# PSUM bank assignment and hand-shaking for the side products that run between the attention heads

A Trainium2 kernel in raw Bass, reviewed for correctness before it was run.

## The reference

~~~python
import numpy as np
import jax
import jax.numpy as jnp
def _softmax(x, axis=-1):
    return jax.nn.softmax(x, axis=axis)
def _gelu(x):
    return jax.nn.gelu(x, approximate=True)
def _silu(x):
    return jax.nn.silu(x)
def _sigmoid(x):
    return jax.nn.sigmoid(x)
def _layernorm(x, axis=-1, eps=1e-05):
    m = jnp.mean(x, axis=axis, keepdims=True)
    v = jnp.var(x, axis=axis, keepdims=True)
    return (x - m) / jnp.sqrt(v + eps)
def _scatter_add(tgt, idx, src, axis=0):
    return tgt.at[idx].add(src)
def _segment_sum(src, seg, n):
    return jax.ops.segment_sum(src, seg, n)
kernel_name = 'mk_gps_d1_gnn_r8_a7daae'
def setup_inputs(seed: int=0):
    np.random.seed(seed)
    _w = jnp.asarray
    def _rec_inputs():
        import jax
        import jax.numpy as jnp
        _gk = jax.random.key(seed)
        x = -0.0001126 + 1 * jax.random.normal(jax.random.fold_in(_gk, 1), (1250, 768), jnp.float32)
        src = jax.random.randint(jax.random.fold_in(_gk, 2), (20000,), 0, 1250, jnp.int32)
        dst = jax.random.randint(jax.random.fold_in(_gk, 3), (20000,), 0, 1250, jnp.int32)
        _o = jnp.argsort(dst, stable=True)
        src = src[_o]
        dst = dst[_o]
        return (x, src, dst)
    x, src, dst = _rec_inputs()
    def _L0_gnn_setup():
        import jax, jax.numpy as jnp
        import numpy as np
        N = 1250
        E = 20000
        D = 768
        H1, C1 = (4, 192)
        H2, C2 = (2, 96)
        EPS = 1e-05
        NEG_SLOPE = 0.2
        def layer_norm(x, g, b):
            mu = x.mean(-1, keepdims=True)
            var = ((x - mu) ** 2).mean(-1, keepdims=True)
            return (x - mu) * jax.lax.rsqrt(var + EPS) * g + b
        def gat_conv(x, src, dst, W, a_src, a_dst, bias, H, C, n):
            h = (x @ W).reshape(n, H, C)
            s_src = (h * a_src).sum(-1)
            s_dst = (h * a_dst).sum(-1)
            e = jax.nn.leaky_relu(s_src[src] + s_dst[dst], NEG_SLOPE)
            emax = jax.ops.segment_max(e, dst, num_segments=n)
            ee = jnp.exp(e - emax[dst])
            denom = jax.ops.segment_sum(ee, dst, num_segments=n)
            alpha = ee / denom[dst]
            out = jax.ops.segment_sum(alpha[:, :, None] * h[src], dst, num_segments=n)
            return out.reshape(n, H * C) + bias
        key = jax.random.key(seed)
        ks = jax.random.split(key, 16)
        sd = 1.0 / np.sqrt(D)
        inp = {'x': jax.random.normal(ks[0], (N, D), jnp.float32), 'edge_index': jax.random.randint(ks[1], (2, E), 0, N, jnp.int64), 'norm_g': jnp.ones((D,), jnp.float32), 'norm_b': jnp.zeros((D,), jnp.float32), 'W1': jax.random.normal(ks[2], (D, H1 * C1), jnp.float32) * sd, 'a_src1': jax.random.normal(ks[3], (H1, C1), jnp.float32) * sd, 'a_dst1': jax.random.normal(ks[4], (H1, C1), jnp.float32) * sd, 'b1': jnp.zeros((H1 * C1,), jnp.float32), 'W2': jax.random.normal(ks[5], (H1 * C1, H2 * C2), jnp.float32) * sd, 'a_src2': jax.random.normal(ks[6], (H2, C2), jnp.float32) * sd, 'a_dst2': jax.random.normal(ks[7], (H2, C2), jnp.float32) * sd, 'b2': jnp.zeros((H2 * C2,), jnp.float32), 'Wu': jax.random.normal(ks[8], (D + H2 * C2, D), jnp.float32) / np.sqrt(D + H2 * C2), 'bu': jnp.zeros((D,), jnp.float32)}
        return inp
    _L0_gnn_all = _L0_gnn_setup()
    _L0_gnn_in = {k: v for k, v in _L0_gnn_all.items() if k in ('norm_g', 'norm_b', 'W1', 'a_src1', 'a_dst1', 'b1', 'W2', 'a_src2', 'a_dst2', 'b2', 'Wu', 'bu')}
    del _L0_gnn_all
    def _L0_mix_setup():
        import jax, jax.numpy as jnp
        import numpy as np
        NUM_HEADS = 12
        def _reference_tuple_inner(x, w_qkv, w_proj, b_proj):
            B, S, E = x.shape
            H = NUM_HEADS
            D = E // H
            qkv = (x @ w_qkv).reshape(B, S, 3, H, D).transpose(2, 0, 3, 1, 4)
            q, k, v = (qkv[0], qkv[1], qkv[2])
            q = jax.nn.elu(q) + 1.0
            k = jax.nn.elu(k) + 1.0
            kv = jnp.einsum('bhsd,bhse->bhde', k, v)
            k_sum = jnp.sum(k, axis=-2)
            z = 1.0 / jnp.einsum('bhsd,bhd->bhs', q, k_sum)
            out = jnp.einsum('bhsd,bhde->bhse', q, kv) * z[..., None]
            out = out.transpose(0, 2, 1, 3).reshape(B, S, E)
            out = out @ w_proj + b_proj
            return (out, kv)
        key = jax.random.key(seed)
        k1, k2, k3 = jax.random.split(key, 3)
        B, S, E = (8, 512, 768)
        x = jax.random.normal(k1, (B, S, E), dtype=jnp.float32)
        w_qkv = jax.random.normal(k2, (E, 3 * E), dtype=jnp.float32) * 0.02
        w_proj = jax.random.normal(k3, (E, E), dtype=jnp.float32) * 0.02
        b_proj = jnp.zeros((E,), dtype=jnp.float32)
        return {'x': x, 'w_qkv': w_qkv, 'w_proj': w_proj, 'b_proj': b_proj}
    _L0_mix_all = _L0_mix_setup()
    _L0_mix_in = {k: v for k, v in _L0_mix_all.items() if k in ('w_qkv', 'w_proj', 'b_proj')}
    del _L0_mix_all
    def _L0_ffn_setup():
        import jax, jax.numpy as jnp
        import numpy as np
        B, S, D = (4, 1024, 768)
        E = 8
        H = 768
        HS = 384
        TOPK_ROUTED = 2
        key = jax.random.key(seed)
        ks = jax.random.split(key, 10)
        w = lambda k, shape: jax.random.normal(k, shape, dtype=jnp.float32) * 0.02
        return {'x': jax.random.normal(ks[0], (B, S, D), dtype=jnp.float32), 'router_w': w(ks[1], (D, E)), 'w_gate': w(ks[2], (E, D, H)), 'w_up': w(ks[3], (E, D, H)), 'w_down': w(ks[4], (E, H, D)), 'ws_gate': w(ks[5], (D, HS)), 'ws_up': w(ks[6], (D, HS)), 'ws_down': w(ks[7], (HS, D)), 'sg_w': w(ks[8], (D, 1)), 'sg_b': jnp.zeros((1,), jnp.float32)}
    _L0_ffn_all = _L0_ffn_setup()
    _L0_ffn_in = {k: v for k, v in _L0_ffn_all.items() if k in ('router_w', 'w_gate', 'w_up', 'w_down', 'ws_gate', 'ws_up', 'ws_down', 'sg_w', 'sg_b')}
    del _L0_ffn_all
    return {'x': x, 'src': src, 'dst': dst, 'L0_gnn_norm_g': _L0_gnn_in['norm_g'], 'L0_gnn_norm_b': _L0_gnn_in['norm_b'], 'L0_gnn_W1': _L0_gnn_in['W1'], 'L0_gnn_a_src1': _L0_gnn_in['a_src1'], 'L0_gnn_a_dst1': _L0_gnn_in['a_dst1'], 'L0_gnn_b1': _L0_gnn_in['b1'], 'L0_gnn_W2': _L0_gnn_in['W2'], 'L0_gnn_a_src2': _L0_gnn_in['a_src2'], 'L0_gnn_a_dst2': _L0_gnn_in['a_dst2'], 'L0_gnn_b2': _L0_gnn_in['b2'], 'L0_gnn_Wu': _L0_gnn_in['Wu'], 'L0_gnn_bu': _L0_gnn_in['bu'], 'L0_mix_w_qkv': _L0_mix_in['w_qkv'], 'L0_mix_w_proj': _L0_mix_in['w_proj'], 'L0_mix_b_proj': _L0_mix_in['b_proj'], 'L0_ffn_router_w': _L0_ffn_in['router_w'], 'L0_ffn_w_gate': _L0_ffn_in['w_gate'], 'L0_ffn_w_up': _L0_ffn_in['w_up'], 'L0_ffn_w_down': _L0_ffn_in['w_down'], 'L0_ffn_ws_gate': _L0_ffn_in['ws_gate'], 'L0_ffn_ws_up': _L0_ffn_in['ws_up'], 'L0_ffn_ws_down': _L0_ffn_in['ws_down'], 'L0_ffn_sg_w': _L0_ffn_in['sg_w'], 'L0_ffn_sg_b': _L0_ffn_in['sg_b']}
def reference(x, src, dst, L0_gnn_norm_g, L0_gnn_norm_b, L0_gnn_W1, L0_gnn_a_src1, L0_gnn_a_dst1, L0_gnn_b1, L0_gnn_W2, L0_gnn_a_src2, L0_gnn_a_dst2, L0_gnn_b2, L0_gnn_Wu, L0_gnn_bu, L0_mix_w_qkv, L0_mix_w_proj, L0_mix_b_proj, L0_ffn_router_w, L0_ffn_w_gate, L0_ffn_w_up, L0_ffn_w_down, L0_ffn_ws_gate, L0_ffn_ws_up, L0_ffn_ws_down, L0_ffn_sg_w, L0_ffn_sg_b):
    import jax
    import jax.numpy as jnp
    def _L0_gnn_ref(x, edge_index, norm_g, norm_b, W1, a_src1, a_dst1, b1, W2, a_src2, a_dst2, b2, Wu, bu):
        import jax, jax.numpy as jnp
        import numpy as np
        N = 1250
        E = 20000
        D = 768
        H1, C1 = (4, 192)
        H2, C2 = (2, 96)
        EPS = 1e-05
        NEG_SLOPE = 0.2
        def layer_norm(x, g, b):
            mu = x.mean(-1, keepdims=True)
            var = ((x - mu) ** 2).mean(-1, keepdims=True)
            return (x - mu) * jax.lax.rsqrt(var + EPS) * g + b
        def gat_conv(x, src, dst, W, a_src, a_dst, bias, H, C, n):
            h = (x @ W).reshape(n, H, C)
            s_src = (h * a_src).sum(-1)
            s_dst = (h * a_dst).sum(-1)
            e = jax.nn.leaky_relu(s_src[src] + s_dst[dst], NEG_SLOPE)
            emax = jax.ops.segment_max(e, dst, num_segments=n)
            ee = jnp.exp(e - emax[dst])
            denom = jax.ops.segment_sum(ee, dst, num_segments=n)
            alpha = ee / denom[dst]
            out = jax.ops.segment_sum(alpha[:, :, None] * h[src], dst, num_segments=n)
            return out.reshape(n, H * C) + bias
        loops = jnp.arange(N, dtype=edge_index.dtype)
        src = jnp.concatenate([edge_index[0], loops])
        dst = jnp.concatenate([edge_index[1], loops])
        x_norm = layer_norm(x, norm_g, norm_b)
        out1 = gat_conv(x_norm, src, dst, W1, a_src1, a_dst1, b1, H1, C1, N)
        out2 = gat_conv(out1, src, dst, W2, a_src2, a_dst2, b2, H2, C2, N)
        combined = jnp.concatenate([x, out2], axis=-1)
        return combined @ Wu + bu
    def _L0_mix_ref(x, w_qkv, w_proj, b_proj):
        import jax, jax.numpy as jnp
        import numpy as np
        NUM_HEADS = 12
        def _reference_tuple_inner(x, w_qkv, w_proj, b_proj):
            B, S, E = x.shape
            H = NUM_HEADS
            D = E // H
            qkv = (x @ w_qkv).reshape(B, S, 3, H, D).transpose(2, 0, 3, 1, 4)
            q, k, v = (qkv[0], qkv[1], qkv[2])
            q = jax.nn.elu(q) + 1.0
            k = jax.nn.elu(k) + 1.0
            kv = jnp.einsum('bhsd,bhse->bhde', k, v)
            k_sum = jnp.sum(k, axis=-2)
            z = 1.0 / jnp.einsum('bhsd,bhd->bhs', q, k_sum)
            out = jnp.einsum('bhsd,bhde->bhse', q, kv) * z[..., None]
            out = out.transpose(0, 2, 1, 3).reshape(B, S, E)
            out = out @ w_proj + b_proj
            return (out, kv)
        return _reference_tuple_inner(x, w_qkv, w_proj, b_proj)[0]
    def _L0_ffn_ref(x, router_w, w_gate, w_up, w_down, ws_gate, ws_up, ws_down, sg_w, sg_b):
        import jax, jax.numpy as jnp
        import numpy as np
        B, S, D = (4, 1024, 768)
        E = 8
        H = 768
        HS = 384
        TOPK_ROUTED = 2
        probs = jax.nn.softmax(x @ router_w, axis=-1)
        gates, idx = jax.lax.top_k(probs, TOPK_ROUTED)
        gates = gates / jnp.sum(gates, axis=-1, keepdims=True)
        n_exp = router_w.shape[1]
        dense_g = jnp.sum(jax.nn.one_hot(idx, n_exp, dtype=x.dtype) * gates[..., None], axis=-2)
        g = jax.nn.silu(jnp.einsum('bsd,edh->bseh', x, w_gate))
        u = jnp.einsum('bsd,edh->bseh', x, w_up)
        expert_out = jnp.einsum('bseh,ehd->bsed', g * u, w_down)
        routed = jnp.einsum('bse,bsed->bsd', dense_g, expert_out)
        shared = jax.nn.silu(x @ ws_gate) * (x @ ws_up) @ ws_down
        alpha = jax.nn.sigmoid(x @ sg_w + sg_b)
        return alpha * shared + (1.0 - alpha) * routed
    edge_index = jnp.stack([src, dst])
    xn = _layernorm(x, axis=-1)
    x = x + _L0_gnn_ref(xn, edge_index, L0_gnn_norm_g, L0_gnn_norm_b, L0_gnn_W1, L0_gnn_a_src1, L0_gnn_a_dst1, L0_gnn_b1, L0_gnn_W2, L0_gnn_a_src2, L0_gnn_a_dst2, L0_gnn_b2, L0_gnn_Wu, L0_gnn_bu) + _L0_mix_ref(xn[None], L0_mix_w_qkv, L0_mix_w_proj, L0_mix_b_proj)[0]
    x = x + _L0_ffn_ref(_layernorm(x, axis=-1)[None], L0_ffn_router_w, L0_ffn_w_gate, L0_ffn_w_up, L0_ffn_w_down, L0_ffn_ws_gate, L0_ffn_ws_up, L0_ffn_ws_down, L0_ffn_sg_w, L0_ffn_sg_b)[0]
    return x
_drawn_inputs = setup_inputs
def setup_inputs(seed=0):
    import zlib
    import numpy as np
    out = dict(_drawn_inputs(seed))
    spreads = {'L0_gnn_norm_g': (1.0, 0.6),
     'L0_gnn_norm_b': (0.0, 0.1),
     'L0_gnn_b1': (0.0, 0.1),
     'L0_gnn_b2': (0.0, 0.1),
     'L0_gnn_bu': (0.0, 0.1),
     'L0_mix_b_proj': (0.0, 0.1)}
    factors = {'L0_gnn_a_src1': 4.553,
     'L0_gnn_a_dst1': 8.0,
     'L0_gnn_a_src2': 8.0,
     'L0_gnn_a_dst2': 8.0,
     'L0_mix_w_qkv': 8.0,
     'L0_mix_w_proj': 8.0,
     'L0_ffn_sg_w': 6.052}
    for name, (base, spread) in spreads.items():
        noise = np.random.default_rng([zlib.crc32(name.encode()), seed]).standard_normal(out[name].shape)
        drawn = base * np.exp(spread * noise) if base else spread * noise
        out[name] = jnp.asarray(drawn.astype(out[name].dtype))
    for name, factor in factors.items():
        out[name] = (out[name] * factor).astype(out[name].dtype)
    return out
~~~

## The kernel before

This version failed with a data race:

~~~text
PsumBankConflict: PSUM bank conflict (core 0): DVE READ(bank6) and the earlier PE WRITE(bank6) both use PSUM bank 6, partitions 0-31, and nothing orders them: the earlier instruction is PE instruction #1553 and engine DVE is only synchronized with PE instructions through #1547. Two engines may not access one 2048-byte PSUM bank within the same 32-partition quadrant at the same time, reads included and whether or not their bytes overlap (here partitions 0-124 on PE and 0-124 on DVE): the bank is one single-ported RAM per partition and the hardware does not arbitrate. On trn2 the NEFF runs to completion and NRT reports TRAINIUM_NC_ERROR_TYPE_PSUM_COLLISION (NRT_EXEC_COMPLETED_WITH_ERR, code 1004), a colliding read can return corrupted data and a colliding Activation or DVE write is mostly dropped; measured for every pairing of a PE write, an Activation read or write and a DVE read or write in one block, clean across quadrants and across banks. Order the two with a semaphore wait, or put them on different banks. (neuron-cc's scheduler fences such pairs, in a pass concourse does not run; Tile serializes the accesses to each PSUM bank.)
Prior Instruction I-3172 :  PE Matmult out=[dt.float32@bank6_set+192:[[512, 125], [1, 192]]] in=[dt.float32@arena_set+50572:[[52900, 128], [1, 192]], dt.float32@arena_set+30257:[[52900, 128], [1, 125]]] start_tensor_calc=False stop_tensor_calc=True tile_size=(128, 128) tile_position=(0, 0)  update:S[side_psum]++1
[cut]
~~~

Parts that the change does not touch are left out, as marked.

~~~python
from contextlib import ExitStack
import concourse.bass as bass
from concourse import mybir
F32 = mybir.dt.float32
BF16 = mybir.dt.bfloat16
F16 = mybir.dt.float16
I32 = mybir.dt.int32
U32 = mybir.dt.uint32
U16 = mybir.dt.uint16
ALU = mybir.AluOpType
ACT = mybir.ActivationFunctionType
AX = mybir.AxisListType
P = 128
EPS = 1e-5
SLOPE = 0.2
MASKED = -1.0e30
ARENA = 52900
SMALL = 3456
class Chain:
    def __init__(self, eng, sem):
        self.eng, self.sem, self.n = eng, sem, 0
    def __call__(self, ins):
        ins.then_inc(self.sem, 1)
        self.n += 1
        return ins
    def wait(self, but=0):
        if self.n > but:
            self.eng.wait_ge(self.sem, self.n - but)
def gps_layer(nc, x, src, dst, norm_g, norm_b, W1, a_src1, a_dst1, b1, W2, a_src2, a_dst2, b2, Wu, bu,
              w_qkv, w_proj, b_proj, router_w, w_gate, w_up, w_down, ws_gate, ws_up, ws_down, sg_w, sg_b,
              out):
    N, D = x.shape
    KD = D // P
    NT = 10
    T = N // NT
    E = src.shape[0]
    EC = E // T
    H1, C1 = a_src1.shape
    H2, C2 = a_src2.shape
    NQ = D // C2
    VW = H2 * (C2 + 1) + 2 * H2
    DG = 3
    G = -(-N // DG)
    NBK = NT * DG
    CW = DG * G
    NCH = (E + NBK * (P - 1)) // P
    NCH += NCH % 2
    NE = router_w.shape[1]
    HS = ws_gate.shape[1]
    NTM = (2 * N + NE * (P - 1)) // P
    assert T * NT == N and T * EC == E and T <= P and G <= 512 and NTM % 2 == 1
    assert C1 == 2 * C2 and H1 * C1 == D and NCH == 186
    with ExitStack() as ctx:
        def sem(name):
            return ctx.enter_context(nc.semaphore(name))
        arena = ctx.enter_context(nc.sbuf_tensor("arena", [P, ARENA], F32))
        ps = [ctx.enter_context(nc.psum_tensor(f"bank{i}", [P, 512], F32)) for i in range(8)]
        def words(off, n, dt=F32):
            v = arena[:, off:off + n]
            return v if dt == F32 else v.bitcast(dt)
        def region(at, size):
            pos = [SMALL + at]
            def take(n, dt=F32):
                w = n if dt in (F32, I32, U32) else (n + 1) // 2
                v = words(pos[0], w, dt)
                pos[0] += w
                assert pos[0] <= SMALL + at + size and pos[0] <= ARENA, (at, size, pos)
                return v
            return take
        small = region(-SMALL, SMALL)
        ident = small(P)
# ... lines 72 to 108 left out
        def scratch(name, shape, dt):
            return nc.dram_tensor(name, shape, dt, kind="Internal").ap()
# ... lines 111 to 116 left out
        XS, KBUF = 20246, 15472
# ... lines 118 to 151 left out
        RC = 16
        RJ = EC // RC
        TC = 8
        NTB = EC // TC
# ... lines 156 to 167 left out
        QN = 2 * T
        NG = NT // 2
# ... lines 170 to 174 left out
        OB = 6
# ... lines 176 to 188 left out
        NPT = 3
# ... lines 190 to 197 left out
        FW = 192
        NF = NT * D // FW
        wchunk = take(2 * KD * FW).rearrange("p (b k n) -> p b k n", b=2, k=KD)
        NX = 4
        xrow = take(NX * FW).rearrange("p (b n) -> p b n", b=NX)
        take = region(MASK, V12 - MASK)
        out2 = take(NT * H2 * C2).rearrange("p (t h c) -> p t h c", t=NT, h=H2)
# ... lines 205 to 208 left out
        HG = HS + NE + 1
        KS = HS // P
# ... lines 211 to 215 left out
        WBO = END - 3 * KD * D
# ... lines 217 to 222 left out
        WB = [SMALL + WBO, SMALL]
# ... lines 224 to 230 left out
        def expert_cols(i, at, k, c, n):
            return arena[:, bass.ds(at + ((i * KD + k) * D + c), n)]
        route = region(P - SMALL, D + G)
        lg = route(NT * 9).rearrange("p (t e) -> p t e", t=NT)
# ... lines 235 to 261 left out
        rowsplit = [(0, T // 5 * 5 - 5), (T - 5, 5)]
        def rows_dma(q, to, frm, s):
            for a, n in rowsplit:
                q.dma_start(to[a:a + n], frm[a:a + n]).then_inc(s, 16)
        s_const = sem("const_ready")
        s_rowz = sem("rows_cleared")
# ... lines 268 to 319 left out
        s_bias = sem("bias_copied")
        s_w12s = sem("w12_scaled")
        s_h1p = sem("h1_psum")
        s_h1 = sem("h1_copied")
        s_s1 = sem("scores1_ready")
        s_qps = sem("q_psum")
        s_qexp = sem("q_exp")
        s_qfeat = sem("q_feature")
        s_mixps = sem("mix_psum")
        s_mixn = sem("mix_normalised")
        s_mixTp = sem("mixT_psum")
        s_mixT = sem("mixT_copied")
        s_ohb = sem("chunk_onehots")
        s_cps = sem("chunk_psum")
        s_acc = sem("chunk_counted")
        s_cf = sem("counts_as_float")
        s_mskT = sem("mask_psum")
        s_mask = sem("mask_ready")
        s_xrow = [sem(f"x_block_in{b}") for b in range(NX)]
        s_mst = [sem(f"mixed_block_out{b}") for b in range(NX)]
        s_f = sem("side_psum")
        s_fe = sem("side_taken")
        s_score = sem("scores2_ready")
        s_dst = sem("dst_rows")
        s_big = sem("largest_done")
        s_rowps = sem("row_psum")
        s_row = sem("row_copied")
        s_rowout = sem("rows_out")
        s_srow = sem("score_row_in")
        s_ab = sem("dst_rows_in")
        s_u = sem("head_u")
        s_t = sem("head_t")
        s_e = sem("head_exp")
        s_pt = sem("head_p")
        s_ptused = sem("head_p_used")
        s_hout = sem("head_out")
        s_o2p = sem("out2T_psum")
        s_o2 = sem("out2T_copied")
        s_o2ones = sem("out2T_ones")
        s_wub = sem("wub_in")
        s_fin = sem("gnn_psum")
        s_fin_taken = sem("gnn_taken")
        s_dve = sem("dve_step")
        s_act = sem("act_step")
        s_pool = sem("pool_step")
        ROWSETS = [("s", 0, H1)] + [("ab", H1 + H2 + 2 * n, 2) for n in range(H1)] + [("s", H1, H2)] \
            + [("ab", H1 + H2 + 2 * n, 2) for n in range(H1, H1 + H2)]
        AB = [1, 2, 3, 4, 6, 7]
        S2 = 5
        PIECES = [(0, 4), (4, 4), (8, 2)]
        def side_mask(st):
            return 1 if st >= 2 else 0
        SIDE_START1 = 12
        def side_layer1(h, st):
            return ((3, 1, 1, 1, 1, 0, 0, 0, 0, 0) if h < 2 else (2, 1, 1, 1, 1, 0, 0, 0, 0, 0) if h == 2 else (0,) * NT)[st]
        SIDE_START2 = 14
        def side_layer2(h, st):
            return ((2, 2, 2, 1, 1, 1, 1, 1, 1, 1) if h == 0 else (1, 0, 1, 0, 1, 0, 1, 0, 1, 0))[st]
        SIDE_END = 8
        assert sum(side_mask(s) for s in range(NT)) + SIDE_START1 + sum(side_layer1(h, s) for h in range(H1) for s in range(NT)) == NF
        SIDE2 = [side_layer2(h, s) for h in range(H2) for s in range(NT)]
        assert SIDE_START2 + sum(SIDE2) + SIDE_END == NF, SIDE2
        s_ws = sem("shared_weights_in")
        s_wsd = sem("shared_down_in")
        s_sgb = sem("sg_bias_in")
        s_xf = sem("xf_ready")
        s_lg = sem("logits_copied")
        s_picked = sem("picked")
        s_epre = sem("slot_psum")
        s_et = sem("tile_expert")
        s_sloti = sem("row_slots")
        s_rows = sem("rows_scattered")
        s_exin = sem("softmax_in")
        s_exout = sem("softmax_exp")
        s_sgp = sem("shared_gate_psum")
        s_sup = sem("shared_up_psum")
        s_ssil = sem("shared_silu")
        s_sh = sem("shared_h")
        s_shT = sem("shared_hT_psum")
        s_shTs = sem("shared_hT_sb")
        s_sdn = sem("shared_down_psum")
        s_sout = sem("shared_added")
        s_ew = [sem(f"expert_w{i}_in") for i in range(3)]
        s_xg = [sem(f"slot_rows_in{b}") for b in range(2)]
        s_g = sem("gate_psum")
        s_up = sem("up_psum")
        s_slot_xT = sem("slot_xT_psum")
        s_ht = sem("hT_psum")
        s_y = sem("y_psum")
        s_silu = sem("silu_ready")
        s_xTs = sem("slot_xT_sb")
        s_h = sem("h_ready")
        s_hTs = sem("hT_sb")
        s_yd = sem("y_added")
        s_fout = sem("out_rows_written")
        s_padinfo = sem("slot_info_padding")
        s_padout = sem("slot_info_padded")
        s_tokid = sem("token_ids")
        s_gate = sem("gates_ready")
        s_info = sem("slot_info_scattered")
        s_infoin = sem("slot_info_in")
        s_accz = sem("acc_cleared")
        s_accin = sem("out_rows_in")
        s_accout = sem("out_rows_added")
        def over_tiles(eng, tile):
            tile(0, 0)
            tile(1, 1)
            with eng.Fori(1, NTM // 2 - 1) as i:
                tile(2 * i, 0)
                tile(2 * i + 1, 1)
            for j in range(NTM - 3, NTM):
                tile(j, j % 2)
        def first_two(j):
            return isinstance(j, int) and j < 2
        def use(j, b):
            return (j - b) // 2 + 1 if isinstance(j, int) else None
        def wait_use(eng, s, j, b, each, ago=0):
            if isinstance(j, int):
                eng.wait_ge(s, each * ((j - b) // 2 + 1 - ago))
            else:
                eng.wait_ge(s, (j - b) * (each // 2) + each * (1 - ago))
        def ffn_sync(sp):
            sp.wait_ge(s_ptused, NT * (H1 + H2))
            sp.wait_ge(s_fe, 2 * NF)
            sp.dma_start(wsg[:, :, HS:HS + NE], router_w.rearrange("(k p) n -> p k n", p=P)).then_inc(s_ws, 16)
            sp.dma_start(wsg[:, :, HS + NE:HG], sg_w.rearrange("(k p) n -> p k n", p=P),
# ... lines 446 to 512 left out
        def ffn_pe(pe, xf_turn):
# ... lines 514 to 595 left out
            def tile(j, b):
# ... lines 597 to 616 left out
                def h_transposes(i):
                    if last:
                        pe.wait_ge(s_hTs, 2 * j)
                    else:
                        pe.wait_ge(s_xTs, 2 * j + 3 + i)
                    pe.wait_ge(s_h, 2 * j + 1 + i)
# ... lines 623 to 625 left out
                def down(blocks):
                    for k in blocks:
                        for o in range(2):
                            ins = tp.matmul(ps[4 + o][:, 0:384], hT[:, b, k], expert_cols(2, at, k, o * 384, 384),
                                            start=(k == 0), stop=(k == KD - 1))
                    return ins
                pe.wait_ge(s_ew[1], e * 16 + 16)
                if not (isinstance(j, int) and j == 0):
# ... lines 634 to 845 left out
        def _(sp):
# ... lines 847 to 867 left out
            def load_chunk(w, c):
                sp.dma_start(wchunk[:, c % 2], w[:, c * FW:(c + 1) * FW].rearrange("(k p) n -> p k n", p=P)).then_inc(s_wb[c % 2], 16)
            def load_xrow(u):
                t, c = u % NT, u // NT
                rows_dma(sp, xrow[0:T, u % NX], x_rows[:, t, c * FW:(c + 1) * FW], s_xrow[u % NX])
            sp.wait_ge(s_acc, NCH)
            sp.wait_ge(s_mixps, NT)
# ... lines 875 to 878 left out
            for u in range(NF):
                t, c = u % NT, u // NT
                sp.wait_ge(s_fe, u + 1)
                rows_dma(sp, mixed_dram[:, t, c * FW:(c + 1) * FW], xrow[0:T, u % NX], s_mst[u % NX])
                if u + 3 < NF:
                    if u:
# ... lines 885 to 894 left out
            for c in range(NF // NT):
                rows_dma(sp, x2[0:T, :, c * FW:(c + 1) * FW], mixed_dram[:, :, c * FW:(c + 1) * FW], s_x[c])
            for c in range(2, NF // NT):
                sp.wait_ge(s_fe, NF + NT * (c - 1))
                load_chunk(Wu[0:D], c)
            sp.wait_ge(s_big, H1 + H2)
# ... lines 901 to 945 left out
        def _(pe):
# ... lines 947 to 1026 left out
            for t in range(NT):
                for hf in range(2):
                    if t == 0:
                        pe.wait_ge(s_wb[0], 16)
                    else:
                        pe.wait_ge(s_kexp, 2 * (t - 1) + hf + 1)
                    for k in range(KD):
# ... lines 1034 to 1037 left out
                for hf in range(2):
                    if t == 0:
                        pe.wait_ge(s_wb[1], 16)
                    else:
                        pe.wait_ge(s_vsb, 2 * (t - 1) + hf + 1)
                    for k in range(KD):
# ... lines 1044 to 1061 left out
            def w1_turn(h, i):
                g = 4 * h + i
                if g >= 2:
                    pe.wait_ge((s_w1ta, s_w1td)[i % 2], (g - 2) // 2 + 1)
                else:
                    pe.wait_ge(s_w1, 80)
                    pe.wait_ge(s_kexp, 2 * NT)
                c = (2 * h + i // 2) * C2
                for b in range(3):
                    ins = tp.transpose(ps[i % 2][0:C2, b * P:(b + 1) * P], w1[:, 3 * (i % 2) + b, c:c + C2], ident)
                ins.then_inc(s_w1t, 1)
            def w12_product(h, kp):
                g = 3 * h + kp
                if g >= 2:
                    pe.wait_ge((s_w12a, s_w12d)[g % 2], (g - 2) // 2 + 1)
                else:
                    pe.wait_ge(s_vsb, 2 * NT)
                    pe.wait_ge(s_w2a, 3)
                pe.wait_ge(s_w1ta, 2 * h + 2)
                pe.wait_ge(s_w1td, 2 * h + 2)
                for i in range(2):
                    k = 2 * kp + i
                    for f in range(2):
                        ins = tp.matmul(ps[2 + g % 2][:, i * VW:(i + 1) * VW], w1T[0:C2, h % 2, f, k * P:(k + 1) * P],
                                        w2x[0:C2, 2 * h + f, :], start=(f == 0), stop=(f == 1))
                ins.then_inc(s_w12p, 1)
            for i in range(4):
                w1_turn(0, i)
            for h in range(H1):
                for kp in range(3):
                    w12_product(h, kp)
                    count_edges(1)
                    if h + 1 < H1:
                        for i in ((0, 1), (2,), (3,))[kp]:
                            w1_turn(h + 1, i)
                    count_edges(1)
            for q in range(NQ):
                ins = tp.matmul(ps[0][0:T, 0:VW], b1col[0:C2, q:q + 1].to_broadcast([C2, T]), w2x[0:C2, q, :],
                                start=(q == 0), stop=(q == NQ - 1))
            ins.then_inc(s_b1p, 1)
            pe.wait_ge(s_kvx, 1)
            pe.wait_ge(s_w12a, 6)
            pe.wait_ge(s_w12d, 6)
            for k in range(KD):
                for hf in range(2):
                    ins = tp.matmul(ps[4 + hf][0:T, 0:2 * VW], bcol[:, k:k + 1].to_broadcast([P, T]),
                                    w12x[:, k, 2 * hf:2 * hf + 2, :], start=(k == 0), stop=(k == KD - 1))
                ins.then_inc(s_biasp, 1)
            pe.wait_ge(s_b1r, 1)
            for t in range(NT):
                for hf in range(2):
                    q = 2 * t + hf
                    if q >= 4:
                        pe.wait_ge(s_h1, q - 3)
                    for k in range(KD):
                        if q == 0:
                            pe.wait_ge(s_w12s, k + 1)
                        ins = tp.matmul(ps[q % 4][0:T, 0:2 * VW], xnT[:, k, t * T:(t + 1) * T],
                                        w12x[:, k, 2 * hf:2 * hf + 2, :], start=(k == 0), stop=(k == KD - 1))
                        if k == KD - 1:
                            ins.then_inc(s_h1p, 1)
                        if k not in (0, 3):
                            count_edges(1)
            def attend(t):
                pe.wait_ge(s_qfeat, KD * (t // 2 + 1))
                if t:
                    pe.wait_ge(s_mixn, 2 * t)
                else:
                    pe.wait_ge(s_kvx, 1)
                for pr in range(KD):
                    ins = tp.matmul(ps[2 + pr // 3][0:T, (pr % 3) * 130:(pr % 3) * 130 + 130],
                                    qphi[:, (t // 2) % 2, pr, (t % 2) * T:(t % 2 + 1) * T], kvx[:, pr, :], start=True, stop=True)
                ins.then_inc(s_mixps, 1)
            def turn_rows(i, col):
                if i:
                    pe.wait_ge(s_row, i)
                else:
                    pe.wait_ge(s_s1, 1)
                    pe.wait_ge(s_bias, 2)
                tp.transpose(ps[5][0:ROWSETS[i][2] * NT, 0:T], col, ident[0:T, 0:T]).then_inc(s_rowps, 1)
            def turn_mix(t):
                pe.wait_ge(s_mixn, 2 * t + 2)
                for hf in range(2):
                    if t:
                        pe.wait_ge(s_mixT, 2 * (t - 1) + hf + 1)
                    elif hf:
                        pe.wait_ge(s_row, 1)
                    for i in range(3):
                        k = 3 * hf + i
                        ins = tp.transpose(ps[4 + hf][:, i * T:(i + 1) * T], mixrow[0:T, t % 2, k * P:(k + 1) * P], ident[0:T, 0:T])
                    ins.then_inc(s_mixTp, 1)
            pe.wait_ge(s_wq, 16)
            pe.wait_ge(s_h1, 2 * NT)
            for g in range(NG):
                for mb in range(KD):
                    q = KD * g + mb
                    if q >= 2:
                        pe.wait_ge(s_qexp, q - 1)
                    for k in range(KD):
                        ins = tp.matmul(ps[q % 2][:, 0:QN], wq[:, k, mb * P:(mb + 1) * P], xnT[:, k, g * QN:(g + 1) * QN],
                                        start=(k == 0), stop=(k == KD - 1))
                        if k == KD - 1:
                            ins.then_inc(s_qps, 1)
                        if k % 2:
                            count_edges(1)
                    if q == 0:
                        turn_rows(0, s1rows[0:T, 0:H1 * NT])
                    if g:
                        t = 2 * (g - 1) + mb // 3
                        if mb % 3 == 0:
                            attend(t)
                        if mb % 3 == 2:
                            turn_mix(t)
            count_edges(NCH)
            for t in range(NT - 2, NT):
                attend(t)
                turn_mix(t)
            side = [0]
            def side_units(n):
                for _ in range(n):
                    u = side[0]
                    t, c = u % NT, u // NT
                    if t == 0:
                        pe.wait_ge(s_wb[c % 2], 16 * (c // 2 + 2))
                    if u == 0:
                        pe.wait_ge(s_acc, NCH)
                        pe.wait_ge(s_mixT, 2 * NT)
                    if u == NF:
                        pe.wait_ge(s_spill, 32)
                    if u >= 4:
                        pe.wait_ge(s_fe, u - 3)
                    frm = mixT if u < NF else xnT2
                    for k in range(KD):
                        ins = tp.matmul(ps[6 + u // 2 % 2][0:T, u % 2 * FW:(u % 2 + 1) * FW], frm[:, k, t * T:(t + 1) * T], wchunk[:, c % 2, k, :],
                                        start=(k == 0), stop=(k == KD - 1))
                    ins.then_inc(s_f, 1)
                    side[0] = u + 1
            pe.wait_ge(s_qexp, KD * NG)
            pe.wait_ge(s_mixn, 2 * NT)
            pe.wait_ge(s_mixT, 2 * NT)
            for st in range(NT):
                pe.wait_ge(s_cf, st + 1)
                if st >= 2:
                    pe.wait_ge(s_mask, 3 * (st - 1))
                for dt in range(NT):
                    ins = tp.transpose(ps[(st % 2) * 3 + dt // 4][0:T, (dt % 4) * T:(dt % 4 + 1) * T],
                                       tbuf[0:T, st % 2, dt * T:(dt + 1) * T], ident[0:T, 0:T])
                ins.then_inc(s_mskT, 1)
                side_units(side_mask(st))
            pe.wait_ge(s_mask, 3 * NT)
            def heads(H, first, width, values, at, sides, start_units):
                side_units(start_units // 2)
                pe.wait_ge(s_dst, first + 1)
                turn_rows(AB[first], abrows[0:T])
                side_units(start_units - start_units // 2)
                for n in range(first, first + H):
                    for st in range(NT):
                        j = n * NT + st
                        if st == 6 and n + 1 < first + H:
                            pe.wait_ge(s_dst, n + 2)
                            turn_rows(AB[n + 1], abrows[0:T])
                        side_units(sides(n - first, st))
                        pe.wait_ge(s_pt, j + 1)
                        for dt in range(NT):
                            bank, c, per = at(n - first, dt)
                            if st == 0 and c == 0 and n and first == 0:
                                pe.wait_ge(s_hout, NT * (n - 1) + dt + per)
                            ins = tp.matmul(ps[bank][0:T, c * width:(c + 1) * width], ptile[0:T, j % NPT, dt * T:(dt + 1) * T],
                                            values(n - first, st), start=(st == 0 and c == 0), stop=(st == NT - 1 and c == per - 1),
                                            skip_group_check=True)
                        ins.then_inc(s_ptused, 1)
            pe.wait_ge(s_s1, 2)
            heads(H1, 0, VW, lambda h, st: v12[0:T, st, h, :], lambda h, dt: (dt // 2, dt % 2, 2),
                  side_layer1, SIDE_START1)
            pe.wait_ge(s_hout, NT * H1)
            pe.wait_ge(s_score, 1)
            def turn_out(h, i):
                a, m = PIECES[i]
                pe.wait_ge(s_hout, NT * H1 + NT * h + a + m)
                bank = 4 if h == 0 else (0, 1, 4)[i]
                if h == 0 and i:
                    pe.wait_ge(s_o2, i)
                for d in range(m):
                    ins = tp.transpose(ps[bank][0:C2, d * T:(d + 1) * T], out2[0:T, a + d, h, :], ident[0:T, 0:T])
                ins.then_inc(s_o2p, 1)
            def sides2(h, st):
                if h == 1 and 3 <= st < 6:
                    turn_out(0, st - 3)
                return side_layer2(h, st)
            turn_rows(S2, s2rows[0:T])
            pe.wait_ge(s_score, 2)
            heads(H2, H1, C2 + 1,
                  lambda h, st: h2acc[0:T, st, h * (C2 + 1):(h + 1) * (C2 + 1)], lambda h, dt: (2 * h + dt // 5, dt % 5, 5),
# ... lines 1255 to 1261 left out
            pe.wait_ge(s_o2ones, 1)
            pe.wait_ge(s_fe, 2 * NF)
            def gnn_out(t):
                for hf in range(2):
# ... lines 1266 to 1287 left out
        def _(act):
# ... lines 1289 to 1349 left out
            def rows_out(i):
                kind, at, n = ROWSETS[i]
                act.wait_ge(s_rowps, i + 1)
                if i:
                    act.wait_ge(s_rowout, 16 * i)
                sc.activation(rowst[0:n * NT, 0:T], ps[5][0:n * NT, 0:T], ACT.Copy).then_inc(s_row, 1)
                act.wait_ge(s_row, i + 1)
                act.dma_start(rows_dram[at:at + n].rearrange("h (t p) -> (h t) p", t=NT), rowst[0:n * NT, 0:T]).then_inc(s_rowout, 16)
            def score_row(n):
                if n:
                    act.wait_ge(s_big, n)
                act.wait_ge(s_rowout, 16 * (1 if n < H1 else S2 + 1))
                act.dma_start(srowb[0:T], rows_dram[n].partition_broadcast(T)).then_inc(s_srow, 16)
            def dst_rows(n):
# ... lines 1364 to 1419 left out
            def take_out(h, i):
                a, m = PIECES[i]
                act.wait_ge(s_o2p, 3 * h + i + 1)
                sc.activation(out2T[0:C2, h, a * T:(a + m) * T], ps[4 if h == 0 else (0, 1, 4)[i]][0:C2, 0:m * T], ACT.Identity,
                              bias=b2col[0:C2, h:h + 1]).then_inc(s_o2, 1)
            def aside2(h, st):
# ... lines 1426 to 1436 left out
        def _(dve):
# ... lines 1438 to 1466 left out
            def mean_var(lo, hi):
                step.wait()
                for t in range(lo, hi):
                    ins = dv.bn_aggr(mv[0:T, t, :], stats[0:T, t, :])
                return ins
            for t in range(NT):
                if t % 2 == 0:
# ... lines 1474 to 1545 left out
            def w2_columns(i):
                if i == 0:
                    dve.wait_ge(s_w1, 80)
                    for s in range(2):
                        step(dv.tensor_tensor(a2prod[0:C2, :, s], w2x[0:C2, :, 0:2 * C2 + 2].rearrange("p q (h c) -> p q h c", h=H2)[:, :, :, 0:C2],
                                              a2bc[0:C2, 2 * C2 * s:2 * C2 * (s + 1)].rearrange("p (h c) -> p h c", h=H2).unsqueeze(1)
                                              .to_broadcast([C2, NQ, H2, C2]), ALU.mult))
                else:
                    step.wait()
                    dv.tensor_reduce(w2x[0:C2, :, 2 * C2 + 2:VW], a2prod[0:C2].rearrange("p q s h c -> p q (s h) c"), AX.X, ALU.add)\
# ... lines 1556 to 1593 left out
            def chunk_onehots(j):
                if j >= NCH:
                    return
                if j >= 4:
                    dve.wait_ge(s_cps, j - 3)
# ... lines 1599 to 1653 left out
                for hf in range(2):
                    q = 2 * t + hf
                    count_edges(4)
                    dve.wait_ge(s_h1p, q + 1)
                    stt(out=v12[0:T, t, 2 * hf:2 * hf + 2].rearrange("p h n -> p (h n)"), in0=ps[q % 4][0:T, 0:2 * VW],
                        scalar=rstd2[0:T, t:t + 1], in1=bias_bc[0:T, hf * 2 * VW:(hf + 1) * 2 * VW],
                        op0=ALU.mult, op1=ALU.add).then_inc(s_h1, 1)
            dve.wait_ge(s_h1, 2 * NT)
            dv.tensor_copy(s1[0:T], v12[0:T, :, :, C2:2 * C2 + 2:C2 + 1]).then_inc(s_s1, 1)
            dve.wait_ge(s_s1, 1)
            dv.memset(v12[0:T, :, :, C2:2 * C2 + 2:C2 + 1], 1.0).then_inc(s_s1, 1)
            def normalise(t, b):
                if b == 0:
                    dve.wait_ge(s_mixps, t + 1)
                    if t >= 2:
                        dve.wait_ge(s_mixTp, 2 * (t - 1))
                acc = ps[2 + b][0:T, 0:390].rearrange("p (k n) -> p k n", k=3)
                step(dv.reciprocal(rden[0:T, 3 * b:3 * b + 3], acc[:, :, P:P + 2]))
                step.wait()
                dv.tensor_tensor(mixrow[0:T, t % 2, b * 384:(b + 1) * 384].rearrange("p (k d c) -> p k d c", k=3, d=2),
                                 acc[:, :, 0:P].rearrange("p k (d c) -> p k d c", d=2),
                                 rden[0:T, 3 * b:3 * b + 3].unsqueeze(3).to_broadcast([T, 3, 2, 64]), ALU.mult)\
                    .then_inc(s_mixn, 1)
            def query_feature(q):
                g, mb = q // KD, q % KD
                dve.wait_ge(s_qexp, q + 1)
                if g >= 2:
                    dve.wait_ge(s_mixps, 2 * (g - 1))
                stt(out=qphi[:, g % 2, mb], in0=qexp[:, q % 2], scalar=1.0, in1=qrelu[:, q % 2],
                    op0=ALU.min, op1=ALU.add).then_inc(s_qfeat, 1)
            for q in range(KD * NG):
                g, mb = q // KD, q % KD
                count_edges(1)
                if q:
                    query_feature(q - 1)
                if g and mb % 3 == 1:
                    normalise(2 * (g - 1) + mb // 3, 0)
                count_edges(1)
                if g and mb % 3 == 1:
                    normalise(2 * (g - 1) + mb // 3, 1)
                count_edges(1)
            query_feature(KD * NG - 1)
            count_edges(NCH)
            for t in range(NT - 2, NT):
                for b in range(2):
                    normalise(t, b)
            taken = [0]
            def take_sides(n):
                for _ in range(n):
                    u = taken[0]
                    t, c = (u % NF) % NT, (u % NF) // NT
                    dve.wait_ge(s_f, u + 1)
                    if u < NF:
                        dve.wait_ge(s_xrow[u % NX], 32 * (u // NX + 1))
                        o = xrow[0:T, u % NX]
                    else:
                        if t == 0:
                            dve.wait_ge(s_x[c], 64)
                        o = x2[0:T, t, c * FW:(c + 1) * FW]
                    dv.tensor_tensor(o, o, ps[6 + u // 2 % 2][0:T, u % 2 * FW:(u % 2 + 1) * FW], ALU.add).then_inc(s_fe, 1)
                    taken[0] = u + 1
            for st in range(NT):
                dve.wait_ge(s_mskT, st + 1)
                for i, (a, n) in enumerate(PIECES):
                    dv.tensor_scalar(mask[0:T, a:a + n, st * T:(st + 1) * T],
                                     ps[(st % 2) * 3 + i][0:T, 0:n * T].rearrange("p (d m) -> p d m", d=n), 0.0, MASKED,
                                     ALU.is_equal, ALU.mult).then_inc(s_mask, 1)
                if st:
                    take_sides(side_mask(st - 1))
            take_sides(side_mask(NT - 1))
            dve.wait_ge(s_mask, 3 * NT)
            def heads(H, first, score, rows_out, late, start_units, sides):
                def largest(n, dt):
                    if dt == 0:
                        dve.wait_ge(s_srow, 16 * (n + 1))
                    step.wait(but=1)
                    step(dv.tensor_tensor_reduce(junk[0:T, dt % 2], mask[0:T, dt], srowb[0:T], 1.0, -3.0e38,
                                                 ALU.add, ALU.max, smax[0:T, dt:dt + 1]))
                def dst_rows(n):
                    ssrc, sdst = score(n - first)
                    step.wait()
                    dv.tensor_tensor(zt[0:T], smax[0:T], sdst, ALU.add).then_inc(s_big, 1)
                    step(dv.tensor_scalar(s02[0:T, n % 2], ssrc, SLOPE, None, ALU.mult))
                    dve.wait_ge(s_big, n + 1)
                    step(stt(out=mt[0:T], in0=zt[0:T], scalar=SLOPE, in1=zt[0:T], op0=ALU.mult, op1=ALU.max))
                    step.wait()
                    if n:
                        dve.wait_ge(s_rowps, AB[n - 1] + 1)
                    step(dv.tensor_tensor(abrow[0:T, 1], sdst, mt[0:T], ALU.subtract))
                    step.wait()
                    stt(out=abrow[0:T, 0], in0=sdst, scalar=SLOPE, in1=mt[0:T], op0=ALU.mult, op1=ALU.subtract).then_inc(s_dst, 1)
                def weigh(n, st):
                    j = n * NT + st
                    dve.wait_ge(s_e, j + 1)
                    if j >= NPT:
                        dve.wait_ge(s_ptused, j - NPT + 1)
                    stt(out=ptile[0:T, j % NPT], in0=tbuf[0:T, j % 2], scalar=1.0, in1=counts[0:T, st, 0:N],
                        op0=ALU.min, op1=ALU.mult).then_inc(s_pt, 1)
                left = start_units
                for dt in range(NT):
                    largest(first, dt)
                    if dt and left:
                        take_sides(1)
                        left -= 1
                dst_rows(first)
                take_sides(left)
                for n in range(first, first + H):
                    more = n + 1 < first + H
                    ssrc = score(n - first)[0]
                    for st in range(NT):
                        j = n * NT + st
                        dve.wait_ge(s_u, j + 1)
                        if st == 0:
                            dve.wait_ge(s_ab, 32 * (n + 1))
                        if j >= 2:
                            dve.wait_ge(s_pt, j - 1)
                        stt(out=tbuf[0:T, j % 2], in0=abbuf[0:T, n % 2, 1], scalar=ssrc[:, st:st + 1], in1=ubuf[0:T, j % 2],
                            op0=ALU.add, op1=ALU.max).then_inc(s_t, 1)
                        if st == 1 and n > first:
# ... lines 1773 to 1788 left out
            def add_head(n):
# ... lines 1790 to 1796 left out
                for dt in range(NT):
                    stt(out=h2acc[0:T, dt], in0=ps[dt // 2][0:T, (dt % 2) * VW:(dt % 2 + 1) * VW], scalar=rec[0:T, dt:dt + 1],
                        in1=h2acc[0:T, dt] if n else b1row[0:T], op0=ALU.mult, op1=ALU.add).then_inc(s_hout, 1)
            def last_head():
                add_head(H1 - 1)
# ... lines 1802 to 1825 left out
            def add_out(t):
# ... lines 1827 to 1831 left out
                row_stats(x2, t)
            dve.wait_ge(s_fe, 2 * NF)
            ffn_dve(dve, step, add_out, mean_var)
_INS = ['x', 'src', 'dst', 'L0_gnn_norm_g', 'L0_gnn_norm_b', 'L0_gnn_W1', 'L0_gnn_a_src1', 'L0_gnn_a_dst1', 'L0_gnn_b1',
# ... lines 1836 to 1838 left out
_OUTS = [((1250, 768), 'float32')]
def kernel(**inputs):
# ... lines 1841 to 1846 left out
    for name in _INS:
        a = _np.ascontiguousarray(inputs[name])
        arrays[f"in_{name}_dram"] = a
        args.append(nc.dram_tensor(f"in_{name}_dram", a.shape, _mybir.dt.from_np(a.dtype), kind="ExternalInput").ap())
    for i, (shape, dtype) in enumerate(_OUTS):
        dt = _mybir.dt.from_np(_np.dtype(dtype))
        args.append(nc.dram_tensor(f"out_{i}_dram", shape, dt, kind="ExternalOutput").ap())
    gps_layer(nc, *args)
    r = _run(nc, [arrays], core_ids=[0])
    got = tuple(r.results[0][f"out_{i}_dram"] for i in range(len(_OUTS)))
    return got[0]
~~~

## The change

The side products were packed two to a bank in banks 6 and 7, so VectorE could read one half while TensorE wrote the other. The change gives each product in flight a bank of its own. The first eight alternate between banks 6 and 7, and the later ones rotate over banks 5, 6 and 7. Bank 5 is shared with the row transposes, so new waits on `s_fe` and `s_row` hand it back and forth.

~~~diff
--- before.py
+++ after.py
@@ -375,8 +375,11 @@
         SIDE_START2 = 14
         def side_layer2(h, st):
             return ((2, 2, 2, 1, 1, 1, 1, 1, 1, 1) if h == 0 else (1, 0, 1, 0, 1, 0, 1, 0, 1, 0))[st]
         SIDE_END = 8
+        def side_bank(u):
+            n = sum(side_mask(st) for st in range(NT))
+            return 6 + u % 2 if u < n else 5 + (u - n) % 3
         assert sum(side_mask(s) for s in range(NT)) + SIDE_START1 + sum(side_layer1(h, s) for h in range(H1) for s in range(NT)) == NF
         SIDE2 = [side_layer2(h, s) for h in range(H2) for s in range(NT)]
         assert SIDE_START2 + sum(SIDE2) + SIDE_END == NF, SIDE2
         s_ws = sem("shared_weights_in")
@@ -1121,8 +1124,10 @@
                         if k == KD - 1:
                             ins.then_inc(s_h1p, 1)
                         if k not in (0, 3):
                             count_edges(1)
+            side = [0]
+            turned = [0]
             def attend(t):
                 pe.wait_ge(s_qfeat, KD * (t // 2 + 1))
                 if t:
                     pe.wait_ge(s_mixn, 2 * t)
@@ -1134,11 +1139,15 @@
                 ins.then_inc(s_mixps, 1)
             def turn_rows(i, col):
                 if i:
                     pe.wait_ge(s_row, i)
+                    before = [w for w in range(side[0]) if side_bank(w) == 5]
+                    if before:
+                        pe.wait_ge(s_fe, before[-1] + 1)
                 else:
                     pe.wait_ge(s_s1, 1)
                     pe.wait_ge(s_bias, 2)
+                turned[0] = i + 1
                 tp.transpose(ps[5][0:ROWSETS[i][2] * NT, 0:T], col, ident[0:T, 0:T]).then_inc(s_rowps, 1)
             def turn_mix(t):
                 pe.wait_ge(s_mixn, 2 * t + 2)
                 for hf in range(2):
@@ -1175,9 +1184,8 @@
             count_edges(NCH)
             for t in range(NT - 2, NT):
                 attend(t)
                 turn_mix(t)
-            side = [0]
             def side_units(n):
                 for _ in range(n):
                     u = side[0]
                     t, c = u % NT, u // NT
@@ -1187,13 +1195,16 @@
                         pe.wait_ge(s_acc, NCH)
                         pe.wait_ge(s_mixT, 2 * NT)
                     if u == NF:
                         pe.wait_ge(s_spill, 32)
-                    if u >= 4:
-                        pe.wait_ge(s_fe, u - 3)
+                    before = [w for w in range(u) if side_bank(w) == side_bank(u)]
+                    if before:
+                        pe.wait_ge(s_fe, before[-1] + 1)
+                    if side_bank(u) == 5:
+                        pe.wait_ge(s_row, turned[0])
                     frm = mixT if u < NF else xnT2
                     for k in range(KD):
-                        ins = tp.matmul(ps[6 + u // 2 % 2][0:T, u % 2 * FW:(u % 2 + 1) * FW], frm[:, k, t * T:(t + 1) * T], wchunk[:, c % 2, k, :],
+                        ins = tp.matmul(ps[side_bank(u)][0:T, 0:FW], frm[:, k, t * T:(t + 1) * T], wchunk[:, c % 2, k, :],
                                         start=(k == 0), stop=(k == KD - 1))
                     ins.then_inc(s_f, 1)
                     side[0] = u + 1
             pe.wait_ge(s_qexp, KD * NG)
@@ -1709,9 +1720,9 @@
                     else:
                         if t == 0:
                             dve.wait_ge(s_x[c], 64)
                         o = x2[0:T, t, c * FW:(c + 1) * FW]
-                    dv.tensor_tensor(o, o, ps[6 + u // 2 % 2][0:T, u % 2 * FW:(u % 2 + 1) * FW], ALU.add).then_inc(s_fe, 1)
+                    dv.tensor_tensor(o, o, ps[side_bank(u)][0:T, 0:FW], ALU.add).then_inc(s_fe, 1)
                     taken[0] = u + 1
             for st in range(NT):
                 dve.wait_ge(s_mskT, st + 1)
                 for i, (a, n) in enumerate(PIECES):
~~~

## The check

The check is the build for the chip, then a run in the instruction-level simulator with its race detector on. The run must end, and the outputs must be finite and agree with the reference within bounds. The ways it can end:

A. it passes
B. a data race: two accesses to the same memory (SBUF, PSUM or DRAM) that nothing orders, a PSUM bank conflict among them
C. a semaphore race: a wait that different increments can meet, or an increment or clear that is not ordered with a wait and can change what the wait sees
D. deadlock or hang: instructions wait on each other for ever, whether the build finds the cycle, the simulator stops, or the run times out
E. NaN or inf turns up in an output or on the way
F. wrong values: finite, but they differ from the reference by more than the check allows
G. a read of memory that was never written or still holds another tile's data, or an access out of bounds
H. the build refuses the kernel: no space, an operand or instruction that the hardware rules do not allow, or a check of the builder such as low-precision accumulation
I. the chip stops the program with an error

## The review, before the run

**The reported conflict.** The old pair was unit 0, read by VectorE, against unit 1, written by TensorE, both in bank 6. Now units 0 to 7 use `6 + u % 2`, so these two are in different banks. A later unit in the same bank waits for `s_fe >= before[-1] + 1`. VectorE raises `s_fe` once per unit, in order, so the write follows the read. The PSUM page's rule, one engine at a time per bank and quadrant, holds here.

**The switch at u = 8.** There are eight mask units. Unit 8 takes bank 5, unit 9 takes bank 6 after unit 6, and unit 10 takes bank 7 after unit 7. Bank 5 was last used by the odd-`st` mask transposes. `pe.wait_ge(s_mask, 3 * NT)` closes those, and `s_mixT >= 2 * NT` closes `turn_mix`. Safe.

**Bank 5, rows against sides.** `turn_rows` waits for the last bank-5 unit to be taken. A bank-5 unit waits for `s_row >= turned[0]`, which ScalarE raises with its copy. ScalarE and VectorE reads of the bank are therefore ordered through TensorE. Safe.

**Other banks.** Layer-1 heads use 0–4, layer-2 heads 0–3 and `turn_out` 0, 1 and 4. None meets 5–7. `gnn_out` comes after `s_fe >= 2 * NF`. Safe.

**Shapes and totals.** `[0:T, 0:FW]` is 192 fp32 words, inside one bank. Writer and reader both call `side_bank(u)`. The sums are 8 + 12 + 20 = 40 and 14 + 18 + 8 = 40. `start=(k == 0)` now has a bank to itself. Numerics do not change.

**New cycles through `s_row`.** In layer 2, head 0, unit 62 (st 5) and unit 65 (st 8) fall in bank 5. Unit 65 waits for ScalarE to copy the row transposed at st 6. That is harmless if ScalarE calls `rows_out` before it needs a later VectorE step. The call is not shown, but the next head's row load needs it early.

**Least trusted: the start of each `heads`.** The mask-phase stop came before either `heads` ran, so that failure says nothing about this part. TensorE issues `side_units(start_units // 2)`, then `pe.wait_ge(s_dst, first + 1)`, then `turn_rows`, then the other half. With `SIDE_START1 = 12`, only units 8–13 are issued before the wait.

VectorE starts with `left = start_units` and does `take_sides(1)` after each `largest` with `dt` from 1 to 9. That makes up to nine takes before `dst_rows(first)`, which is what raises `s_dst`. If it is passed the same 12, the takes go as follows:

- `dt` 1 to 6 take units 8 to 13.
- `dt` 7 asks for unit 14 with `dve.wait_ge(s_f, 15)`.
- TensorE has raised `s_f` only to 14 and is waiting for `s_dst >= 1`.
- `dst_rows(0)` is behind the VectorE wait.

Neither engine can move. More banks do not help, because TensorE is stopped at `s_dst` and not for lack of a slot. Layer 2 has the same shape: 14 // 2 = 7 units issued against nine wanted.

Equal arguments escape this only at zero or from 18 up. The VectorE calls are in omitted lines. The matching parameter name and the tail `take_sides(left)`, useful only above nine, suggest that the full constants are passed. If only half is passed there, the cycle vanishes and the rest looks sound. The edit leaves this ordering as it was.

**In-flight depth.** From unit 8 on, depth falls from four units to three. `side_layer1` asks for three at st 0, whose predecessors were taken by then. With `NPT = 3`, VectorE can run about two tiles past TensorE, so the `turn_rows` wait at st 6 does not close a loop of its own.

Chances: A 31%, B 6%, C 2%, D 54%, E 1%, F 3%, G 1%, H 1%, I 1%.

Forecast: D.

## The result

The version deadlocked.

~~~text
DeadlockException: Deadlock detected!
simulate(): machine quiescent with 6 timeline(s) still parked — deadlock:
  core 0 I-12622: parked on SemWait { wait: SyncWait { sync_type: semaphore, id: 185, ant_name: Some("side_psum"), wait_mode: sem_ge_imm, wait_value: Some(15), wait_reg: None }, receive_overhead_ns: 11 }
  core 0 I-200: parked on SemWait { wait: SyncWait { sync_type: semaphore, id: 186, ant_name: Some("side_taken"), wait_mode: sem_ge_imm, wait_value: Some(15), wait_reg: None }, receive_overhead_ns: 0 }
  core 0 I-3335: parked on SemWait { wait: SyncWait { sync_type: semaphore, id: 188, ant_name: Some("dst_rows"), wait_mode: sem_ge_imm, wait_value: Some(1), wait_reg: None }, receive_overhead_ns: 12 }
  core 0 I-561: parked on SemWait { wait: SyncWait { sync_type: semaphore, id: 189, ant_name: Some("largest_done"), wait_mode: sem_ge_imm, wait_value: Some(6), wait_reg: None }, receive_overhead_ns: 35 }
  core 0 I-564: parked on DeviceAcquire { device: Engine { engine: Pool, component: WAIT_STAGE }, role: OTHER, parts: DeviceParts { mask: 65535, mode: 0 } }
  core 0 I-7610: parked on SemWait { wait: SyncWait { sync_type: semaphore, id: 190, ant_name: Some("row_psum"), wait_mode: sem_ge_imm, wait_value: Some(2), wait_reg: None }, receive_overhead_ns: 4 }
  Core 0: PE waits for DVE, DVE waits for PE.
  The program has branches, so an instruction said to be still to come may never run.
  Core 0: PE is stuck at I-3335 (EventSemaphore, just before kernel.py:1150): dst_rows (Sem188) is 0 and must be >= 1. DVE I-12642 (TensorScalarPtr, kernel.py:1755) would add 1, but comes 14 instructions after I-12622, where DVE is stuck; 5 more instructions would add to it.
  Core 0: DVE is stuck at I-12622 (EventSemaphore, just before kernel.py:1724): side_psum (Sem185) is 14 and must be >= 15. PE I-3344 (Matmult, kernel.py:1206) would add 1, but comes 8 instructions after I-3335, where PE is stuck; 65 more instructions would add to it.
  Core 0: ACT is stuck at I-7610 (EventSemaphore, just before kernel.py:1366): row_psum (Sem190) is 1 and must be >= 2. PE I-3336 (Matmult, kernel.py:1150) would add 1, but comes 1 instruction after I-3335, where PE is stuck; 6 more instructions would add to it.
  Core 0: SP is stuck at I-200 (DMACopy, kernel.py:265): side_taken (Sem186) is 14 and must be >= 15. DVE I-12623 (TensorTensor, kernel.py:1724) would add 1, but comes 1 instruction after I-12622, where DVE is stuck; 65 more instructions would add to it.
[cut]
~~~

## The repair

A later version passed the same check. Against the failing version:

~~~diff
--- before.py
+++ after.py
@@ -1754,26 +1754,27 @@
                     step.wait()
                     stt(out=abrow[0:T, 0], in0=sdst, scalar=SLOPE, in1=mt[0:T], op0=ALU.mult, op1=ALU.subtract).then_inc(s_dst, 1)
                 def weigh(n, st):
                     j = n * NT + st
                     dve.wait_ge(s_e, j + 1)
                     if j >= NPT:
                         dve.wait_ge(s_ptused, j - NPT + 1)
                     stt(out=ptile[0:T, j % NPT], in0=tbuf[0:T, j % 2], scalar=1.0, in1=counts[0:T, st, 0:N],
                         op0=ALU.min, op1=ALU.mult).then_inc(s_pt, 1)
-                left = start_units
+                left = start_units // 2
                 for dt in range(NT):
                     largest(first, dt)
                     if dt and left:
                         take_sides(1)
                         left -= 1
+                take_sides(left)
                 dst_rows(first)
-                take_sides(left)
+                take_sides(start_units - start_units // 2)
                 for n in range(first, first + H):
                     more = n + 1 < first + H
                     ssrc = score(n - first)[0]
                     for st in range(NT):
                         j = n * NT + st
                         dve.wait_ge(s_u, j + 1)
                         if st == 0:
                             dve.wait_ge(s_ab, 32 * (n + 1))
                         if j >= 2:
~~~

## Which parts matter

Each of these was run through the same check:

- only the part of the repair at lines 1763 to 1763 (from `left = start_units`) of the failing version: deadlocked, as before
- only the part of the repair at lines 1769 to 1770 (from `dst_rows(first)`) of the failing version: deadlocked, as before

## Why

**Code order on each engine.** In its `heads`, TensorE runs `side_units(start_units // 2)`, then `pe.wait_ge(s_dst, first + 1)`, then `turn_rows`, then the other half of the side units. In its own `heads`, VectorE sets `left = start_units`. It then loops over ten `dt`, with one `take_sides(1)` after each `largest` while `dt and left`. Only after the loop does it call `dst_rows(first)`, whose last instruction raises `s_dst`.

**The arithmetic.** Eight mask units come first, so units 0–7 are issued and taken before layer 1. With `SIDE_START1 = 12`, TensorE issues 12 // 2 = 6 more, units 8–13, and `s_f` stands at 14. It then waits for `s_dst >= 1`.

VectorE takes units 8–13 at `dt` 1 to 6, which brings `s_fe` to 14. At `dt` 7 it asks for unit 14 through `dve.wait_ge(s_f, u + 1)`, that is 15.

TensorE would raise `s_f` to 15 in the second half of its side units, behind its `s_dst` wait. VectorE would raise `s_dst` in `dst_rows(first)`, behind its `s_f` wait. This is the tool's pair: it reports "side_psum (Sem185) is 14 and must be >= 15" and "dst_rows (Sem188) is 0 and must be >= 1", each with its increment still to come behind the other.

The other named engines are downstream. ACT waits for the second row transpose, "row_psum (Sem190) is 1 and must be >= 2". SP waits for the fifteenth taken unit.

**What the bank change has to do with it.** By reading, nothing. The new `s_fe` and `s_row` waits are not where an engine stands, and the diff does not touch this ordering. The earlier version stopped in the mask phase, before this point. That it would have deadlocked here too is not run.

**The repair.** It makes VectorE's split match TensorE's: half the start units before `dst_rows(first)`, the rest after.

- `left = start_units // 2` removes the reported cycle, because VectorE now asks only for units 8–13 before it raises `s_dst`.
- `take_sides(start_units - start_units // 2)` takes the other six.

The runs show that neither part suffices. With only lines 1769–1770, `left` is still 12, so the same wait at `dt` 7 returns. With only line 1763, `left` is 0 after the loop, so the old `take_sides(left)` takes nothing and six takes are lost. If the omitted loop follows `side_layer1`, VectorE takes at most 8 + 6 + 20 = 34 units in layer 1. Unit 37, in bank 7, needs unit 34 taken, `s_fe >= 35`. TensorE then stops there at the latest, and VectorE stops behind `s_ptused`.

The added `take_sides(left)` before `dst_rows` does nothing for 6 or 7 units over nine chances. It guards larger constants; leaving it out is not run. The repair is a cure: the order of work changes and no wait is dropped. Layer 2 has the same shape, 7 units issued against nine wanted, and the same lines fix it.

**Not settled.** The VectorE calls of `heads` are left out. The stop at unit 14 shows only that `left` began above six. The message of the two partial runs is not printed, so where the line-1763 run stopped is inferred. Which engine owns I-561 is not stated.

## On a chip

It would hang a chip as well: two in-order instruction streams each hold the increment that the other waits for, with no dependence on timing. This rests on the code and on the Trainium skill's "Debugging Trainium Hangs", which names an unsatisfiable set of semaphore waits as a cause of kernel hangs and a timed-out execution as the sign; no chip run is shown.

## The review in hindsight

The review was right in letter, place and numbers. The deciding step was to set the two `heads` side by side and count: six units issued before the `s_dst` wait against up to nine taken before `dst_rows(first)`. It named `dt` 7, unit 14, `s_f` at 14 against 15 and `s_dst >= 1`; the tool printed both waits with those values. It also kept the missing VectorE call arguments as a stated condition.

The second half of one sentence does not hold: "If only half is passed there, the cycle vanishes and the rest looks sound." With half passed, `left` runs down to 0 in the loop and the later `take_sides(left)` takes nothing, so the second half of the start units is never taken there. Setting `left` to half on its own is nearly that case, and its run deadlocked. Adding up VectorE's takes, 8 + 6 + 20 = 34 against 40 issued in layer 1, would have shown the shortfall, on the assumption that the omitted loop follows `side_layer1`.

## What to carry to other kernels

When a producer splits its work around a wait, check how the consumer's own work is split at the matching signal: count what is issued before the wait against what is consumed before the signal. Then compare the totals too, since a split that removes the first cycle can leave units that nobody takes, which by reading is what one line of this repair alone does; its run deadlocked. When a version stopped early, the order of everything after that stop is untested, so trace it again even if the new change does not touch it.
